# A change to a kernel

A Trainium2 kernel in raw Bass. Each change is traced through the code before it is run; then its result is given, and at the end why.

## The inputs

From the reference program:

~~~python
kernel_name = 'mk_sandwich_d2_jaxref_r8_f634f7'
~~~

The reference program's inputs, by name, type and shape:

~~~text
L0_attn_x: float32 [2, 512, 256]
L0_attn_rms_w: float32 [256]
L0_attn_wq: float32 [256, 256]
L0_attn_bq: float32 [256]
L0_attn_wk: float32 [256, 256]
L0_attn_bk: float32 [256]
L0_attn_wv: float32 [256, 256]
L0_attn_bv: float32 [256]
L0_attn_wo: float32 [256, 256]
L0_attn_bo: float32 [256]
L0_ffn_router_w: float32 [8, 256]
L0_ffn_down_w: float32 [8, 16, 256]
L0_ffn_up_w: float32 [8, 256, 16]
L1_attn_wq: float32 [256, 256]
L1_attn_wk: float32 [256, 256]
L1_attn_wv: float32 [256, 256]
L1_attn_wo: float32 [256, 256]
L1_attn_lq1: float32 [32]
L1_attn_lk1: float32 [32]
L1_attn_lq2: float32 [32]
L1_attn_lk2: float32 [32]
L1_ffn_router_w: float32 [256, 64]
L1_ffn_router_bias: float32 [64]
L1_ffn_wg: float32 [64, 256, 64]
L1_ffn_wu: float32 [64, 256, 64]
L1_ffn_wd: float32 [64, 64, 256]
L1_ffn_swg: float32 [2, 256, 256]
L1_ffn_swu: float32 [2, 256, 256]
L1_ffn_swd: float32 [2, 256, 256]
~~~

## The kernel

This version passes the check below. Parts that the changes do not touch are left out, as marked.

~~~python
import math
from contextlib import ExitStack
import numpy as np
import concourse.bass as bass
from concourse import mybir
P = 128
B, S, D = 2, 512, 256
TOK = B * S
NT = TOK // P
TB = S // P
KT = D // P
HEADS0, HD0 = 16, 16
ROT = HD0 // 2
MAPS = 16
HEADS1, HD1 = 8, 32
HH = HD1 // 2
E0, I0 = 8, 16
E1, F1, TOPK1 = 64, 64, 4
SH, HS = 2, 256
# ... lines 20 to 23 left out
SLOT = (32, 64)
DH = (ROT, HH)
GROUPS = (4, 8)
# ... lines 27 to 42 stand in the diff
        H = sb("H", [P, NT, D])
        XN = sb("XN", [P, NT, D])
        XT = sb("XT", [P, B, KT, S])
        XTall = XT[:, :, :, :]
        QK = sb("QK", [P, 2, 2 * D])
        RA = sb("RA", [P, 2 * D])
        RB = sb("RB", [P, 2 * D])
        QP0 = sb("QP0", [P, B, TB, 2 * D])
# ... lines 51 to 66 stand in the diff
        wo_sb = sb("wo_sb", [P, KT, D])
        bqkv_sb = sb("bqkv_sb", [P, 3 * D])
        bo_sb = sb("bo_sb", [P, D])
        rms_sb = sb("rms_sb", [P, KT])
        wrd_sb = sb("wrd_sb", [P, KT, E0 + E0 * I0])
        up_sb = sb("up_sb", [P, D])
# ... lines 73 to 75 left out
        rb_sb = sb("rb_sb", [P, E1])
        iota_f = sb("iota_f", [P, E1])
# ... lines 78 to 85 left out
        rs1 = sb("rs1", [P, 2, 32])
        den = sb("den", [P, HEADS0])
# ... lines 88 to 107 stand in the diff
        s_ld = sem("s_ld")
        s_x = sem("s_x")
# ... lines 110 to 112 left out
        s_dv = sem("s_dv")
        s_ac = sem("s_ac")
        s_pool = sem("s_pool")
# ... lines 116 to 120 left out
        s_xn = sem("s_xn")
# ... lines 122 to 137 left out
        s_pv = sem("s_pv")
# ... lines 139 to 142 left out
        s_ont = sem("s_ont")
        s_wo = sem("s_wo")
# ... lines 145 to 152 stand in the diff
        s_aw = sem("s_aw")
        s_awps = sem("s_awps")
# ... lines 155 to 157 left out
        s_lamd = sem("s_lamd")
        s_lame = sem("s_lame")
# ... lines 160 to 176 stand in the diff
        def slot(l, m):
            per = P // SLOT[l]
# ... lines 179 to 187 left out
        def split_parts(dv, did, settle, qp, kp, rq, rk, d):
# ... lines 189 to 193 left out
            did(dv.tensor_tensor(qp[:, :, 2 * d:3 * d], rq, qp[:, :, 0:d], ALU.subtract))
            did(dv.tensor_tensor(kp[:, :, d:2 * d], rk, kp[:, :, 0:d], ALU.subtract), s_pad)
        @block.sync
# ... lines 197 to 203 stand in the diff
            sp.dma_start(bqkv_sb[:, :], bqkv0.partition_broadcast(P)).then_inc(s_w0, 16)
            sp.dma_start(rope_sb[:, :, :, :], rope).then_inc(s_w0, 16)
            sp.dma_start(bo_sb[:, :], bo0.partition_broadcast(P)).then_inc(s_w0, 16)
            sp.dma_start(wo_sb[:, :, :], wo0.rearrange("(k p) n -> p k n", p=P)).then_inc(s_w0, 16)
            sp.dma_start(wrd_sb[:, :, :], wrd0.rearrange("(k p) n -> p k n", p=P)).then_inc(s_w0, 16)
            sp.dma_start(up_sb[:, :], up0).then_inc(s_w0, 16)
            sp.dma_start(lv_sb[:, :, :].rearrange("p a c -> p (a c)"), lvec.partition_broadcast(P)).then_inc(s_ld, 16)
            sp.dma_start(r1_sb[:, :, :], router1.rearrange("(k p) n -> p k n", p=P)).then_inc(s_ld, 16)
            sp.dma_start(rb_sb[:, :], rbias1.partition_broadcast(P)).then_inc(s_ld, 16)
            sp.wait_ge(s_qkv, NT)
# ... lines 214 to 240 stand in the diff
            sp.dma_start(out[S:TOK, :].rearrange("(t p) d -> p t d", p=P), X[:, TB:NT, :]).then_inc(s_out, 16)
            sp.wait_ge(s_out, 32)
        @block.gpsimd
# ... lines 244 to 249 stand in the diff
                pe.wait_ge(s_xn, 2 * k + b + 1)
                for kt in range(KT):
                    for i in range(TB):
                        mm = pe.transpose(bank(2 * b + kt)[:, i * P:(i + 1) * P],
                                          XN[:, b * TB + i, kt * P:(kt + 1) * P], ident[:, :])
                mm.then_inc(s_xtps, 1)
            def project(l, b, i):
# ... lines 257 to 262 left out
                for kt in range(KT):
                    mm = pe.matmul(bank(6 + i % 2)[:, 0:D], XT[:, b, kt, i * P:(i + 1) * P],
                                   wq_sb[:, kt, 2 * D:3 * D], start=(kt == 0), stop=(kt == KT - 1))
                mm.then_inc(s_qkv, 1)
            def turn_padded(l, b, i):
                c = b * TB + i
                pe.wait_ge(s_pad, l * NT + c + 1)
                for n, (q, g0) in enumerate(tunits(l)):
# ... lines 271 to 280 left out
                    mm.then_inc(s_tps, 1)
# ... lines 282 to 323 left out
            def weigh1(b, q):
# ... lines 325 to 328 left out
                G = q // 2
                for j in range(TB):
# ... lines 331 to 334 left out
                    for k in range(4):
                        pr = PR[:, (base + k) % PSLOTS, PCOL[j]:PCOL[j] + S - j * P]
                        mm = pe.matmul(bank(7)[32 * k:32 * k + 32, j * P:S], ones32[:, :], pr,
                                       start=(j == 0), stop=(j == TB - 1), tile_position=(0, 32 * k))
                mm.then_inc(s_pv, 1)
# ... lines 340 to 345 left out
            def scores_n(l, b, n):
# ... lines 347 to 350 left out
                g, row = slot(l, m)
                o = bank(3 * (n % 2), 3)
                for j in (0, 1, 3, 2):
# ... lines 354 to 357 left out
                    mm = pe.matmul(blk[:, 0:P], identb[:, :], masksb[:, 0, :], start=False, stop=True)
                mm.then_inc(s_sc, 1)
            def out_proj(l, b, i, lhs):
                c = b * TB + i
                if c >= 2:
                    pe.wait_ge((s_woe, s_woe1)[l], c - 1)
                for kt in range(KT):
# ... lines 365 to 371 stand in the diff
                turn_tokens(0, b)
            for b in range(B):
                prepare(0, b)
            for b in range(B):
                pe.wait_ge(s_tev, tcount(0, B - 1, TB - 1))
                pe.wait_ge(s_qkve, NT)
# ... lines 378 to 389 left out
                for i in range(TB):
# ... lines 391 to 393 left out
                    for g in range(4):
                        mm = pe.transpose(bank(i % 2)[:, g * P:(g + 1) * P], OT[:, g, i * P:(i + 1) * P], ident[:, :])
                    mm.then_inc(s_otps, 1)
# ... lines 397 to 402 left out
                    mm.then_inc(s_ontps, 1)
# ... lines 404 to 408 left out
            for b in range(B):
# ... lines 410 to 418 left out
                mm.then_inc(s_rd, 1)
            for b in range(B):
# ... lines 421 to 423 left out
                mm.then_inc(s_awps, 1)
                pe.wait_ge(s_awt, b + 1)
                for i in range(TB):
                    mm = pe.matmul(bank(4 + 2 * b + i // 2)[:, i % 2 * D:(i % 2 + 1) * D], RA[:, i * P:(i + 1) * P],
                                   up_sb[:, :], start=True, stop=True)
                mm.then_inc(s_up, 1)
# ... lines 430 to 436 left out
            pe.wait_ge(s_qkve1, NT)
# ... lines 438 to 445 left out
            pe.wait_ge(s_woe1, NT)
            for b in range(B):
                turn_tokens(3, b)
            for b in range(B):
                pe.wait_ge(s_xt, 6 + b + 1)
                for i in range(TB):
                    for kt in range(KT):
# ... lines 453 to 503 stand in the diff
            counts = {}
            def did(ins, s=None):
                s = s or s_ac
                ins.then_inc(s, 1)
                counts[id(s)] = counts.get(id(s), 0) + 1
                last[:] = [s, counts[id(s)]]
            def settle():
                sc.wait_ge(last[0], last[1])
# ... lines 512 to 519 left out
            def store_xt(k, b):
                sc.wait_ge(s_xtps, 2 * k + b + 1)
                for kt in range(KT):
                    ins = sc.activation(XT[:, b, kt, :], bank(2 * b + kt), ACT.Copy,
# ... lines 524 to 531 left out
            def exps(l, b):
                for n in range(MAPS):
                    c = (2 * l + b) * MAPS + n
                    sc.wait_ge(s_sc, c + 1)
                    if c >= PSLOTS:
                        sc.wait_ge(s_pv, (c - PSLOTS) // 4 + 1)
# ... lines 538 to 582 left out
            for b in range(B):
                for i in range(TB):
                    c = b * TB + i
                    sc.wait_ge(s_qkv, NT + c + 1)
                    if c >= 2:
                        sc.wait_ge(s_pad, NT + c - 1)
# ... lines 589 to 595 left out
            for b in range(B):
                for i in range(TB):
                    c = b * TB + i
                    sc.wait_ge(s_wo, NT + c + 1)
# ... lines 600 to 604 left out
            for b in range(B):
                store_xt(3, b)
# ... lines 607 to 631 stand in the diff
        def _(dv):
            last = [None, 0]
            counts = {}
            def did(ins, s=None):
                s = s or s_dv
                ins.then_inc(s, 1)
                counts[id(s)] = counts.get(id(s), 0) + 1
                last[:] = [s, counts[id(s)]]
            def settle():
                dv.wait_ge(last[0], last[1])
# ... lines 642 to 654 left out
            def add_norm(k, b):
                normalise(k, b, H, H)
                settle()
                t = slice(b * TB, (b + 1) * TB)
                did(dv.tensor_tensor(X[:, t, :], X[:, t, :], H[:, t, :], ALU.add))
# ... lines 660 to 669 stand in the diff
            did(dv.memset(KP0[:, :, :], 0.0))
            did(dv.memset(VA[:, :, :, :], 0.0))
# ... lines 672 to 766 left out
            def choose(b, E, k, lg, bias):
                src = lgs[:, :, 0:E]
                did(dv.tensor_reduce(red[:, 0:TB], lg, AX.X, ALU.max))
                if bias is not None:
                    did(dv.tensor_tensor(src, lg, bias, ALU.add))
                else:
                    did(dv.tensor_copy(src, lg))
                settle()
                did(dv.tensor_tensor(shl[:, :, 0:E], lg, red[:, 0:TB].unsqueeze(2).broadcast_to([P, TB, E]), ALU.subtract))
                for i in range(TB):
                    did(dv.max(top[:, i, :], lgs[:, i, 0:E]))
                settle()
                for i in range(TB):
                    did(dv.max_index(idx[:, i, :], top[:, i, :], lgs[:, i, 0:E]))
                settle()
                did(dv.tensor_copy(idxf[:, :, :], idx[:, :, :]))
                for n in range(k):
                    settle()
                    did(dv.tensor_tensor((oh if n == 0 else oh2)[:, :, 0:E], bc(iota_f[:, 0:E], TB),
                                         idxf[:, :, n].unsqueeze(2).broadcast_to([P, TB, E]), ALU.is_equal))
                    if n:
                        settle()
                        did(dv.tensor_tensor(oh[:, :, 0:E], oh[:, :, 0:E], oh2[:, :, 0:E], ALU.add))
# ... lines 790 to 827 left out
            for b in range(B):
                for i in range(TB):
# ... lines 830 to 839 left out
                    if c >= 2:
                        dv.wait_ge(s_tps, 2 * NT + 4 * (c - 1))
# ... lines 842 to 844 left out
            for b in range(B):
                for q in range(4):
                    dv.wait_ge(s_pv, 8 + b * 4 + q + 1)
                    G, half = q // 2, q % 2
# ... lines 849 to 861 left out
            for b in range(B):
                add_norm(5, b)
                stats(6, b, X)
# ... lines 865 to 907 stand in the diff
            for b in range(B):
                normalise(7, b, H, H)
                settle()
# ... lines 911 to 917 stand in the diff
    ang = (np.arange(S, dtype=np.float32)[:, None] * freqs[None, :]).astype(np.float64)
    cos, sin = np.cos(ang), np.sin(ang)
    even = (np.arange(ROT) % 2 == 0)[None, :]
    rope = np.stack([np.where(even, cos, sin), np.where(even, -sin, cos), cos, sin], axis=1).astype(np.float32)
    rope = np.ascontiguousarray(rope.reshape(TB, P, 4, ROT).transpose(1, 0, 2, 3))
# ... lines 923 to 939 stand in the diff
        "wqkv0": c(np.concatenate([a["L0_attn_wq"], a["L0_attn_wk"], a["L0_attn_wv"]], axis=1)),
        "bqkv0": c(np.concatenate([a["L0_attn_bq"], a["L0_attn_bk"], a["L0_attn_bv"]])),
        "wo0": c(a["L0_attn_wo"]), "bo0": c(a["L0_attn_bo"]),
        "wrd0": c(np.concatenate([a["L0_ffn_router_w"].T, a["L0_ffn_down_w"].reshape(E0 * I0, D).T], axis=1)),
        "up0": c(a["L0_ffn_up_w"].transpose(0, 2, 1).reshape(E0 * I0, D)),
        "wqkv1": c(np.concatenate([a["L1_attn_wq"].T, a["L1_attn_wk"].T, a["L1_attn_wv"].T], axis=1)),
# ... lines 946 to 952 stand in the diff
    from concourse.bass_utils import run_bass_kernel_spmd
    arrays = {**layouts({k: np.asarray(v) for k, v in inputs.items()}), **constants()}
# ... lines 955 to 961 stand in the diff
~~~

## The check

Each version is built for the chip and then run in the instruction-level simulator with its race detector on. The run must end, and the outputs must be finite and agree with the reference within bounds. A version can fail by a data race, a semaphore race, a deadlock, NaN or inf, wrong values, a read of memory that it has not written, or a refusal by the build. The simulator fills memory that was never written with NaN and refuses most reads of bytes that still belong to an earlier tile.

## Change 1, to the kernel above

~~~diff
--- before.py
+++ after.py
@@ -27,16 +27,23 @@
 PCOL = [0, 512, 1024, 896]
 PW = 1280
 PSLOTS = 6
-PAIRS = E1 // 2 + SH * HS // P
-RING = 4
-def build(nc, x, rms_w, wqkv0, bqkv0, wo0, bo0, wrd0, up0, wqkv1, wo1, lvec, router1, rbias1, wmoe,
-          rope, ident_in, mask_in, out, comb_dram):
-    f32, f32r, bf16, u32 = mybir.dt.float32, mybir.dt.float32r, mybir.dt.bfloat16, mybir.dt.uint32
+NSB = SH * HS // P
+NTILE = -(-(TOK * TOPK1 + E1 * (P - 1)) // P // 8) * 8
+U = 8
+LAG_GU, LAG_TA, LAG_D = 1, 3, 5
+NBODY = NTILE // U
+MAGIC = 12582912.0
+def build(nc, x, rms_w, wqkv0, bqkv0, wo0, bo0, wrd0, up0, wqkv1, wo1, lvec, router1, rbias1, wgu1, wd1,
+          wsgu, wsd, rope, ident_in, mask_in, before_in, out, h_dram, y_dram):
+    f32, f32r, bf16, f16 = mybir.dt.float32, mybir.dt.float32r, mybir.dt.bfloat16, mybir.dt.float16
+    u32, i32 = mybir.dt.uint32, mybir.dt.int32
     ALU, ACT, AX = mybir.AluOpType, mybir.ActivationFunctionType, mybir.AxisListType
     ctx = ExitStack()
     with ctx:
         def sb(name, shape, dt=f32):
             return ctx.enter_context(nc.sbuf_tensor(name, shape, dt))
+        def at(name, offset, shape, dt):
+            return nc.alloc_sbuf_tensor_at(name, shape, dt, offset=offset)
         def sem(name):
             return ctx.enter_context(nc.semaphore(name))
         X = sb("X", [P, NT, D])
@@ -51,16 +58,19 @@
         KP0 = sb("KP0", [P, 2, 2 * D])
         QKP1 = QP0[:, :, :, :].rearrange("p b t c -> p b (t c)").rearrange(
             "p r (a c) -> p r a c", a=2)
-        QT = sb("QT", [P, B, 8, S], f32r)
-        KTr = sb("KTr", [P, B, 8, S], f32r)
+        arena = sb("arena", [P, 3 * 8192])
+        base = nc.lookup_mloc(arena).addr
+        QT = at("QT", base, [P, B, 8, S], f32r)
+        KTr = at("KTr", base + 4 * 8192, [P, B, 8, S], f32r)
+        PR = at("PR", base + 8 * 8192, [P, PSLOTS, PW], f32)
+        WGU = arena[:, 0:E1 * KT * P]
+        WD = arena[:, E1 * KT * P:E1 * KT * P + E1 // 2 * D]
         VA = sb("VA", [P, NT, HEADS0, 32])
         V1 = VA[:, :, :, :].rearrange("p t h c -> p t (h c)")[:, :, 0:D]
-        PR = sb("PR", [P, PSLOTS, PW])
         OT = sb("OT", [P, 4, S])
         ones32 = sb("ones32", [P, 32])
         ident = sb("ident", [P, P])
         identb = sb("identb", [P, P], bf16)
-        masks = sb("masks", [P, 2, P])
         masksb = sb("masksb", [P, 2, P], bf16)
         rope_sb = sb("rope_sb", [P, TB, 4, ROT])
         wq_sb = sb("wq_sb", [P, KT, 3 * D])
@@ -88,20 +98,56 @@
         lgs = sb("lgs", [P, TB, E1])
         shl = sb("shl", [P, TB, E1])
         exl = sb("exl", [P, TB, E1])
-        oh = sb("oh", [P, TB, E1])
-        oh2 = sb("oh2", [P, TB, E1])
+        oh = sb("oh", [P, TB, E0])
+        oh2 = sb("oh2", [P, TB, E0])
         top = sb("top", [P, TB, 8])
         idx = sb("idx", [P, TB, 8], u32)
         idxf = sb("idxf", [P, TB, 8])
         red = sb("red", [P, 2 * TB])
         eps_sb = sb("eps_sb", [P, 2])
         NA, NB = RA, RB
-        ringW = PR[:, 0:3, :].rearrange("p a c -> p (a c)")[:, 0:RING * 768].rearrange(
-            "p (r c) -> p r c", r=RING)
-        combB = QP0[:, :, :, :].rearrange("p b t c -> p (b t c)").rearrange("p (r c) -> p r c", r=4)
-        act = OT[:, 0:2, :]
-        act2 = OT[:, 2:4, :]
-        combT = QK[:, :, :].rearrange("p a c -> p (a c)")
+        q0 = QP0[:, :, :, :].rearrange("p b t c -> p (b t c)")
+        XG = q0[:, 0:U * D].rearrange("p (r c) -> p r c", r=U)
+        XGT = q0[:, U * D:U * D + 4 * D].rearrange("p (r c) -> p r c", r=4)
+        Y = q0[:, U * D + 4 * D:U * D + 8 * D].rearrange("p (r c) -> p r c", r=4)
+        kf = KP0[:, :, :].rearrange("p r c -> p (r c)")
+        A = kf[:, 0:4 * P].rearrange("p (r c) -> p r c", r=4)
+        AT = kf[:, 4 * P:8 * P].rearrange("p (r c) -> p r c", r=4)
+        SG = up_sb[:, :].rearrange("p (r c) -> p r c", r=4)
+        vf = VA[:, :, :, :].rearrange("p t h c -> p (t h c)")
+        OH = vf[:, 0:NT * TOPK1 * E1].rearrange("p (t k e) -> p t k e", t=NT, k=TOPK1)
+        PRD = vf[:, NT * TOPK1 * E1:2 * NT * TOPK1 * E1].rearrange("p (t k e) -> p t k e", t=NT, k=TOPK1)
+        NC = NT * TOPK1
+        LO1 = vf[:, NC * E1:2 * NC * E1].bitcast(f16).rearrange("p (n c) -> p n c", n=NC)
+        HI1 = wq_sb[:, :, :].rearrange("p k c -> p (k c)").bitcast(f16).rearrange(
+            "p (n c) -> p n c", n=NC)
+        WSGU = H[:, :, :].rearrange("p t c -> p (t c)").rearrange("p (n c) -> p n c", n=NSB)
+        WSD = QK[:, :, :].rearrange("p a c -> p (a c)").rearrange("p (n c) -> p n c", n=NSB)
+        SACT = [OT[:, 2 * (n % 2):2 * (n % 2) + 2, :].rearrange("p a c -> p (a c)") if n < 2 else
+                XN[:, 4 * (n % 2):4 * (n % 2) + 4, :].rearrange("p a c -> p (a c)") for n in range(NSB)]
+        MKF = kf[:, 4 * P:8 * P].rearrange("p (t e) -> p t e", e=E1)
+        MK = sb("MK", [P, NT, E1], bf16)
+        before = sb("before", [P, P], bf16)
+        onesb = sb("onesb", [P, P], bf16)
+        ones64 = sb("ones64", [P, E1])
+        iota16 = sb("iota16", [P, P], f16)
+        iotaf = RA[:, P:2 * P]
+        tokid = sb("tokid", [P, NT])
+        tile_no = sb("tile_no", [P, 1])
+        tcnt = bqkv_sb[:, 0:4 * E1].rearrange("p (a e) -> p a e", a=4)
+        slotf = sb("slotf", [P, NC])
+        hi = sb("hi", [P, NC])
+        lo = sb("lo", [P, NC])
+        wk = sb("wk", [P, NC])
+        wsum = sb("wsum", [P, 2 * NT])
+        slotu = sb("slotu", [P, NC], u32)
+        tok_of = sb("tok_of", [P, NTILE], u32)
+        ecol = sb("ecol", [P, 2])
+        ediag = sb("ediag", [P, P], bf16)
+        erow = bqkv_sb[:, 4 * E1:4 * E1 + 2 * NTILE].rearrange("p (a t) -> p a t", a=2)
+        odd = sb("odd", [P, 2, NTILE])
+        TABG = sb("TABG", [1, NTILE + 2 * U], i32)
+        TABW = sb("TABW", [1, NTILE + 2 * U], i32)
         PSUM = ctx.enter_context(nc.psum_tensor("PSUM", [P, 8, 512], f32))
         def bank(n, k=1):
             return PSUM[:, n:n + k, :].rearrange("p a c -> p (a c)")
@@ -145,8 +191,6 @@
         s_woe = sem("s_woe")
         s_qkve1 = sem("s_qkve1")
         s_woe1 = sem("s_woe1")
-        s_ones = sem("s_ones")
-        s_g1 = sem("s_g1")
         s_rd = sem("s_rd")
         s_lmax = sem("s_lmax")
         s_ex = sem("s_ex")
@@ -160,17 +204,34 @@
         s_rt = sem("s_rt")
         s_rte = sem("s_rte")
         s_rex = sem("s_rex")
-        s_comb = sem("s_comb")
-        s_cps = sem("s_cps")
-        s_cT = sem("s_cT")
-        s_cd = sem("s_cd")
-        s_wr = [sem(f"s_wr{r}") for r in range(RING)]
+        s_oh = sem("s_oh")
+        s_rank = sem("s_rank")
+        s_ediag = sem("s_ediag")
+        s_eps = sem("s_eps")
+        s_hot = sem("s_hot")
+        s_tok = sem("s_tok")
+        s_idx = sem("s_idx")
+        s_hd = sem("s_hd")
+        s_wgu = sem("s_wgu")
+        s_wd = sem("s_wd")
+        s_ws = sem("s_ws")
         s_gu = sem("s_gu")
         s_sg = sem("s_sg")
         s_gt = sem("s_gt")
-        s_dn = sem("s_dn")
-        s_yT = sem("s_yT")
-        s_yps = sem("s_yps")
+        s_gx = [sem(f"s_gx{r}") for r in range(U)]
+        s_tx = sem("s_tx")
+        s_xe = sem("s_xe")
+        s_gup = sem("s_gup")
+        s_sgs = sem("s_sgs")
+        s_a = sem("s_a")
+        s_ta = sem("s_ta")
+        s_ate = sem("s_ate")
+        s_d = sem("s_d")
+        s_ye = sem("s_ye")
+        s_st = [sem(f"s_st{r}") for r in range(4)]
+        s_yg = [sem(f"s_yg{r}") for r in range(U)]
+        s_sd = sem("s_sd")
+        s_mx = sem("s_mx")
         s_fin = sem("s_fin")
         s_out = sem("s_out")
         block = ctx.enter_context(nc.Block())
@@ -197,7 +258,8 @@
         def _(sp):
             sp.dma_start(X[:, 0:TB, :], x[0:S, :].rearrange("(t p) d -> p t d", p=P)).then_inc(s_x, 16)
             sp.dma_start(ident[:, :], ident_in).then_inc(s_ld, 16)
-            sp.dma_start(masks[:, :, :], mask_in).then_inc(s_ld, 16)
+            sp.dma_start(RB[:, 0:2 * P].rearrange("p (a c) -> p a c", a=2), mask_in).then_inc(s_ld, 16)
+            sp.dma_start(RA[:, 0:P], before_in).then_inc(s_ld, 16)
             sp.dma_start(X[:, TB:NT, :], x[S:TOK, :].rearrange("(t p) d -> p t d", p=P)).then_inc(s_x, 16)
             sp.dma_start(rms_sb[:, :], rms_w).then_inc(s_w0, 16)
             sp.dma_start(wq_sb[:, :, :], wqkv0.rearrange("(k p) n -> p k n", p=P)).then_inc(s_w0, 16)
@@ -214,27 +276,27 @@
             sp.dma_start(wq_sb[:, :, :], wqkv1.rearrange("(k p) n -> p k n", p=P)).then_inc(s_w1, 16)
             sp.wait_ge(s_wo, NT)
             sp.dma_start(wo_sb[:, :, :], wo1.rearrange("(k p) n -> p k n", p=P)).then_inc(s_w1o, 16)
-            sp.wait_ge(s_cT, 2)
-            sp.wait_ge(s_ones, 1)
-            sp.dma_start(comb_dram[0:E1, :], combT[0:E1, :]).then_inc(s_cd, 16)
-            sp.dma_start(comb_dram[E1:2 * PAIRS, :], H[0:2 * PAIRS - E1, 0:4, :].rearrange("p t c -> p (t c)")).then_inc(s_cd, 16)
-            sp.wait_ge(s_cd, 32)
-            wblk = wmoe.rearrange("(a r) p c -> a r p c", r=RING)
-            cblk = comb_dram.rearrange("(a r h) t -> a r h t", r=RING, h=2)
-            def load(it, r, first):
-                if not first:
-                    sp.wait_ge(s_dn, 2 * RING * it + 2 * (r - RING + 1))
-                at = it if first else bass.ds(it, 1)
-                w = wblk[at, r] if first else wblk[at, r].rearrange("a p c -> p (a c)")
-                sp.dma_start(ringW[:, r, :], w).then_inc(s_wr[r], 16)
-                for h in range(2):
-                    row = cblk[at, r, h] if first else cblk[at, r, h].rearrange("a t -> (a t)")
-                    sp.dma_start(combB[64 * h:64 * h + 64, r, :], row.partition_broadcast(64)).then_inc(s_wr[r], 16)
-            for r in range(RING):
-                load(0, r, True)
-            with sp.Fori(1, PAIRS // RING) as it:
-                for r in range(RING):
-                    load(it, r, False)
+            sp.wait_ge(s_pv, 16)
+            for n in range(4):
+                e = slice(16 * n, 16 * (n + 1))
+                sp.dma_start(WGU[:, n * 4096:(n + 1) * 4096].rearrange("p (e c) -> p e c", e=16),
+                             wgu1[e, :, :].rearrange("e p c -> p e c")).then_inc(s_wgu, 16)
+            sp.wait_ge(s_xn, 7)
+            sp.dma_start(h_dram[0:S, :].rearrange("(t p) d -> p t d", p=P), XN[:, 0:TB, :]).then_inc(s_hd, 16)
+            sp.wait_ge(s_xn, 8)
+            sp.dma_start(WSGU, wsgu.rearrange("n p c -> p n c")).then_inc(s_ws, 16)
+            sp.dma_start(WSD, wsd.rearrange("n p c -> p n c")).then_inc(s_ws, 16)
+            sp.dma_start(h_dram[S:TOK, :].rearrange("(t p) d -> p t d", p=P), XN[:, TB:NT, :]).then_inc(s_hd, 16)
+            for n in range(2):
+                sp.dma_start(WD[:, n * 4096:(n + 1) * 4096].rearrange("p (e c) -> p e c", e=16),
+                             wd1[16 * n:16 * (n + 1), :, :].rearrange("e p c -> p e c")).then_inc(s_wd, 16)
+            def store(i, m, row):
+                sp.wait_ge(s_ye, i + 1)
+                sp.dma_start(row, Y[:, m % 4, :]).then_inc(s_st[m % 4], 16)
+            y_rows = y_dram.rearrange("(j m p) d -> j m p d", m=U, p=P)
+            with sp.Fori(0, NBODY) as j:
+                for m in range(U):
+                    store(U * j + m, m, y_rows[bass.ds(j, 1), m].rearrange("a p d -> (a p) d"))
             sp.wait_ge(s_fin, 1)
             sp.dma_start(out[0:S, :].rearrange("(t p) d -> p t d", p=P), X[:, 0:TB, :]).then_inc(s_out, 16)
             sp.wait_ge(s_fin, 2)
@@ -244,6 +306,38 @@
         def _(pool):
             pool.iota(iota_f[:, :], [[1, E1]], base=0, channel_multiplier=0,
                       allow_small_or_imprecise_dtypes=True).then_inc(s_pool, 1)
+            pool.iota(iotaf[:, :], [[1, P]], base=0, channel_multiplier=0,
+                      allow_small_or_imprecise_dtypes=True).then_inc(s_pool, 1)
+            pool.iota(tokid[:, :], [[P, NT]], base=0, channel_multiplier=1,
+                      allow_small_or_imprecise_dtypes=True).then_inc(s_pool, 1)
+            pool.iota(tile_no[:, :], [[1, 1]], base=0, channel_multiplier=1,
+                      allow_small_or_imprecise_dtypes=True).then_inc(s_pool, 1)
+            def shared_gate(n):
+                for h in range(2):
+                    pool.wait_ge(s_sg, 2 * n + h + 1)
+                    sact = SACT[n][:, h * S:(h + 1) * S]
+                    pool.tensor_tensor(sact, sact, (RA, RB)[h][:, :], ALU.mult).then_inc(s_gt, 1)
+            for n in range(NSB - 1):
+                shared_gate(n)
+            pool.wait_ge(s_hd, 32)
+            pool.wait_ge(s_idx, 1)
+            for i in range(NTILE):
+                if i == U:
+                    shared_gate(NSB - 1)
+                if i >= U:
+                    pool.wait_ge(s_tx, i - U + 1)
+                pool.indirect_dma_start(out=XG[:, i % U, :], out_offset=None, in_=h_dram,
+                                        in_offset=bass.IndirectOffsetOnAxis(ap=tok_of[:, i:i + 1], axis=0)
+                                        ).then_inc(s_gx[i % U], 16)
+            pool.wait_ge(s_tx, NTILE)
+            for r in range(4):
+                pool.wait_ge(s_st[r], 16 * NTILE // 4)
+            for n in range(NC):
+                if n >= U:
+                    pool.wait_ge(s_mx, n - U + 1)
+                pool.indirect_dma_start(out=XG[:, n % U, :], out_offset=None, in_=y_dram,
+                                        in_offset=bass.IndirectOffsetOnAxis(ap=slotu[:, n:n + 1], axis=0)
+                                        ).then_inc(s_yg[n % U], 16)
         @block.tensor
         def _(pe):
             def turn_tokens(k, b):
@@ -365,7 +459,7 @@
                     mm = pe.matmul(bank(4 + i % 2)[:, 0:D], lhs(kt), wo_sb[:, kt, :],
                                    start=(kt == 0), stop=(kt == KT - 1))
                 mm.then_inc(s_wo, 1)
-            pe.wait_ge(s_ld, 80)
+            pe.wait_ge(s_ld, 96)
             pe.wait_ge(s_w0, 128)
             pe.wait_ge(s_const, 1)
             for b in range(B):
@@ -453,51 +547,101 @@
                         mm = pe.matmul(bank(4 + b)[:, i * E1:(i + 1) * E1], XT[:, b, kt, i * P:(i + 1) * P],
                                        r1_sb[:, kt, :], start=(kt == 0), stop=(kt == KT - 1))
                 mm.then_inc(s_rt, 1)
-            for b in range(B):
-                pe.wait_ge(s_comb, b + 1)
-                for i in range(TB):
-                    mm = pe.transpose(bank(6 + b)[0:E1, i * P:(i + 1) * P], exl[:, i, :], ident[:, :])
-                mm.then_inc(s_cps, 1)
-            pe.wait_ge(s_cT, 2)
-            pe.wait_ge(s_rte, B)
-            def gate_up(n, r, h):
-                for part in range(2):
+            def shared_up(n):
+                if n == 0:
+                    pe.wait_ge(s_ws, 32)
+                for h in range(2):
+                    if n:
+                        pe.wait_ge(s_sg, 2 * n + h - 1)
+                    for part in range(2):
+                        for kt in range(KT):
+                            w0 = (part * KT + kt) * P
+                            mm = pe.matmul(bank(2 * h + part), WSGU[:, n, w0:w0 + P], XT[:, h, kt, :],
+                                           start=(kt == 0), stop=(kt == KT - 1))
+                    mm.then_inc(s_gu, 1)
+            shared_up(0)
+            pe.wait_ge(s_oh, B)
+            for c in range(NT):
+                o = bank(6)[:, c * E1:(c + 1) * E1]
+                pe.matmul(o, before[:, :], MK[:, c, :], start=True, stop=(c == 0))
+                for c2 in range(c):
+                    pe.matmul(o, onesb[:, :], MK[:, c2, :], start=False, stop=(c2 == c - 1))
+            for c in range(NT):
+                mm = pe.matmul(bank(7)[:, 0:E1], onesb[:, :], MK[:, c, :], start=(c == 0), stop=(c == NT - 1))
+            mm.then_inc(s_rank, 1)
+            shared_up(1)
+            pe.wait_ge(s_ediag, 1)
+            pe.matmul(bank(7)[:, 0:P], onesb[:, :], ediag[:, :], start=True, stop=True).then_inc(s_eps, 1)
+            shared_up(2)
+            for n in range(NC):
+                if n % (NC // 2) == 0:
+                    pe.wait_ge(s_hot, n // (NC // 2) + 1)
+                mm = pe.matmul(bank(5)[:, 0:NTILE], LO1[:, n, :], HI1[:, n, 0:NTILE], start=(n == 0), stop=(n == NC - 1))
+            mm.then_inc(s_tok, 1)
+            shared_up(3)
+            def loads(j):
+                vals = []
+                for tab, top in ((TABG, (E1 - 1) * KT * P), (TABW, (E1 // 2 - 1) * D)):
+                    for q in range(U // 4):
+                        _, v = nc.values_load_multi_w_load_instructions(
+                            tab[0:1, bass.ds(U * j + 4 * q, 4)], engines=[mybir.EngineType.PE], min_val=0, max_val=top,
+                            skip_runtime_bounds_check_because="the expert is at most 63")
+                        vals += v
+                return vals[0:U], vals[U:2 * U]
+            def step(i, m, gu, wd):
+                fixed = isinstance(i, int)
+                def has(lag):
+                    return not fixed or 0 <= i - lag < NTILE
+                def wait(s, value):
+                    if not fixed or value > 0:
+                        pe.wait_ge(s, value)
+                if has(0):
+                    pe.wait_ge(s_gx[m], 2 * i - 2 * m + 16)
+                    wait(s_xe, i - 1)
                     for kt in range(KT):
-                        w0 = (part * KT + kt) * P
-                        mm = pe.matmul(bank(2 * h + part), ringW[:, r, w0:w0 + P], XT[:, h, kt, :],
-                                       start=(kt == 0), stop=(kt == KT - 1))
-                mm.then_inc(s_gu, 1)
-            def down(r, h, start, stop):
-                for half in range(2):
-                    mm = pe.matmul(bank(4 + 2 * h + half), ringW[:, r, 512 + half * P:512 + (half + 1) * P],
-                                   act[:, h, :], start=start, stop=stop, skip_group_check=True)
-                mm.then_inc(s_dn, 1)
-            def blocks(it, r, first):
-                n = RING * it
-                for h in range(2):
-                    if not (first and r == 0):
-                        pe.wait_ge(s_gt, 2 * (n + r) + h - 1)
-                    if h == 0:
-                        pe.wait_ge(s_wr[r], 48 * it + 48)
-                    gate_up(n, r, h)
-                if not (first and r == 0):
-                    for h in range(2):
-                        pe.wait_ge(s_gt, 2 * (n + r) + h - 1)
-                        down((r - 1) % RING, h, first and r == 1, False)
-            for r in range(RING):
-                blocks(0, r, True)
-            with pe.Fori(1, PAIRS // RING) as it:
-                for r in range(RING):
-                    blocks(it, r, False)
-            for h in range(2):
-                pe.wait_ge(s_gt, 2 * PAIRS - 1 + h)
-                down(RING - 1, h, False, True)
-            pe.wait_ge(s_yT, 4)
+                        mm = pe.transpose(bank(m % 2)[:, kt * P:(kt + 1) * P], XG[:, m, kt * P:(kt + 1) * P], ident[:, :])
+                    mm.then_inc(s_tx, 1)
+                if has(LAG_D):
+                    t, r = i - LAG_D, (m - LAG_D) % 4
+                    pe.wait_ge(s_ate, t + 1)
+                    wait(s_ye, t - 1)
+                    pe.matmul(bank(6 + r % 2)[:, 0:D], AT[:, r, :], WD[:, bass.ds(wd[m], D)],
+                              start=True, stop=True).then_inc(s_d, 1)
+                if has(LAG_GU):
+                    t, r = i - LAG_GU, (m - LAG_GU) % 4
+                    pe.wait_ge(s_xe, t + 1)
+                    wait(s_a, t - 1)
+                    for kt in range(KT):
+                        mm = pe.matmul(bank(2 + r % 2)[:, 0:P], XGT[:, r, kt * P:(kt + 1) * P],
+                                       WGU[:, bass.ds(gu[m] + kt * P, P)], start=(kt == 0), stop=(kt == KT - 1))
+                    mm.then_inc(s_gup, 1)
+                if has(LAG_TA):
+                    t, r = i - LAG_TA, (m - LAG_TA) % 4
+                    pe.wait_ge(s_a, t + 1)
+                    wait(s_ate, t - 1)
+                    pe.transpose(bank(4 + r % 2)[:, 0:P], A[:, r, :], ident[:, :]).then_inc(s_ta, 1)
+            pe.wait_ge(s_wgu, 64)
+            pe.wait_ge(s_wd, 32)
+            pe.wait_ge(s_idx, 1)
+            pe.wait_ge(s_sg, 2 * NSB)
+            gu, wd = loads(0)
+            for m in range(U):
+                step(m, m, gu, wd)
+            with pe.Fori(1, NBODY) as j:
+                gu, wd = loads(j)
+                for m in range(U):
+                    step(U * j + m, m, gu, wd)
+            gu, wd = loads(NBODY)
+            for m in range(LAG_D):
+                step(NTILE + m, m, gu, wd)
+            pe.wait_ge(s_ye, NTILE)
+            pe.wait_ge(s_gt, 2 * NSB)
             for c in range(NT):
-                for half in range(2):
-                    mm = pe.transpose(bank(c // 2)[:, (c % 2) * D + half * P:(c % 2) * D + (half + 1) * P],
-                                      OT[:, 2 * (c // TB) + half, c % TB * P:(c % TB + 1) * P], ident[:, :])
-                mm.then_inc(s_yps, 1)
+                for n in range(NSB):
+                    mm = pe.matmul(bank(c // 2)[:, c % 2 * D:(c % 2 + 1) * D], SACT[n][:, c * P:(c + 1) * P], WSD[:, n, :],
+                                   start=(n == 0), stop=(n == NSB - 1))
+                if c % 2:
+                    mm.then_inc(s_sd, 1)
         @block.scalar
         def _(sc):
             last = [None, 0]
@@ -607,25 +751,35 @@
             for g in range(B):
                 sc.wait_ge(s_rte, g + 1)
                 did(sc.activation(exl[:, :, :], shl[:, :, :], ACT.Exp), s_rex)
-                sc.wait_ge(s_cps, g + 1)
-                did(sc.activation(combT[0:E1, g * S:(g + 1) * S], bank(6 + g)[0:E1, :], ACT.Copy), s_cT)
-            def silus(it, r):
-                n = RING * it
+            for n in range(NSB):
                 for h in range(2):
-                    sc.wait_ge(s_gu, 2 * (n + r) + h + 1)
-                    if isinstance(n, int) and n + r == 0:
-                        pass
-                    else:
-                        sc.wait_ge(s_gt, 2 * (n + r) + h - 1)
-                    sc.activation(act2[:, h, :], bank(2 * h), ACT.Silu).then_inc(s_sg, 1)
-            for r in range(RING):
-                silus(0, r)
-            with sc.Fori(1, PAIRS // RING) as it:
-                for r in range(RING):
-                    silus(it, r)
-            sc.wait_ge(s_dn, 2 * PAIRS)
-            for k in range(4):
-                did(sc.activation(OT[:, k, :], bank(4 + k), ACT.Copy), s_yT)
+                    sc.wait_ge(s_gu, 2 * n + h + 1)
+                    if n:
+                        sc.wait_ge(s_gt, 2 * n + h - 1)
+                    did(sc.activation((RA, RB)[h][:, :], bank(2 * h), ACT.Silu))
+                    if n == 2 and h == 0:
+                        sc.wait_ge(s_hd, 32)
+                    did(sc.activation(SACT[n][:, h * S:(h + 1) * S], bank(2 * h + 1), ACT.Copy), s_sg)
+            def step(i, m):
+                fixed = isinstance(i, int)
+                def wait(s, value):
+                    if not fixed or value > 0:
+                        sc.wait_ge(s, value)
+                if not fixed or i < NTILE:
+                    sc.wait_ge(s_tx, i + 1)
+                    wait(s_gup, i - 3)
+                    sc.activation(XGT[:, m % 4, :], bank(m % 2)[:, 0:D], ACT.Copy).then_inc(s_xe, 1)
+                if not fixed or i >= 1:
+                    r = (m - 1) % 4
+                    sc.wait_ge(s_gup, i)
+                    wait(s_a, i - 4)
+                    sc.activation(SG[:, r, :], bank(2 + r % 2)[:, 0:F1], ACT.Silu).then_inc(s_sgs, 1)
+            for m in range(U):
+                step(m, m)
+            with sc.Fori(1, NBODY) as j:
+                for m in range(U):
+                    step(U * j + m, m)
+            step(NTILE, 0)
             for b in range(B):
                 rstd_of(7, b)
         @block.vector
@@ -660,10 +814,17 @@
                 settle()
             def bc(ap, n):
                 return ap.unsqueeze(1).broadcast_to([P, n, ap.shape[-1]])
-            dv.wait_ge(s_ld, 80)
+            dv.wait_ge(s_ld, 96)
             did(dv.tensor_copy(identb[:, :], ident[:, :]))
-            did(dv.tensor_copy(masksb[:, :, :], masks[:, :, :]))
+            did(dv.tensor_copy(masksb[:, :, :], RB[:, 0:2 * P].rearrange("p (a c) -> p a c", a=2)))
+            did(dv.tensor_copy(before[:, :], RA[:, 0:P]))
             did(dv.memset(ones32[:, :], 1.0))
+            did(dv.memset(onesb[:, :], 1.0))
+            did(dv.memset(ones64[:, :], 1.0))
+            did(dv.memset(TABG[:, :], 0))
+            did(dv.memset(TABW[:, :], 0))
+            dv.wait_ge(s_pool, 4)
+            did(dv.tensor_copy(iota16[:, :], iotaf[:, :]))
             did(dv.memset(eps_sb[:, 0:1], EPS))
             did(dv.memset(eps_sb[:, 1:2], HH * RMS_EPS1))
             did(dv.memset(QP0[:, :, :, :], 0.0))
@@ -865,43 +1026,131 @@
             for b in range(B):
                 normalise(6, b, X, XN, s_xn)
             for b in range(B):
+                t = slice(b * TB, (b + 1) * TB)
                 dv.wait_ge(s_rt, b + 1)
+                lg = bank(4 + b)[:, 0:TB * E1].rearrange("p (i e) -> p i e", e=E1)
                 if b:
-                    dv.wait_ge(s_cps, b)
-                lg = bank(4 + b)[:, 0:TB * E1].rearrange("p (i e) -> p i e", e=E1)
-                settle()
-                choose(b, E1, TOPK1, lg, bc(rb_sb[:, :], TB))
-                did(dv.memset(red[:, TB:2 * TB], 0.0), s_rte)
+                    dv.wait_ge(s_rex, b)
+                settle()
+                choose(b, E1, 0, lg, bc(rb_sb[:, :], TB))
+                settle()
+                did(dv.tensor_tensor(OH[:, t, :, :], iota_f[:, :].unsqueeze(1).unsqueeze(1).broadcast_to([P, TB, TOPK1, E1]),
+                                     idxf[:, :, 0:TOPK1].unsqueeze(3).broadcast_to([P, TB, TOPK1, E1]), ALU.is_equal), s_rte)
+                settle()
+                with nc.allow_low_precision(reason="zeros and ones"):
+                    did(dv.tensor_reduce(MK[:, t, :], OH[:, t, :, :].rearrange("p t k e -> p t e k"), AX.X, ALU.add), s_oh)
                 dv.wait_ge(s_rex, b + 1)
                 settle()
-                did(dv.tensor_tensor(oh[:, :, :], oh[:, :, :], exl[:, :, :], ALU.mult))
-                settle()
-                did(dv.tensor_reduce(red[:, 0:TB], oh[:, :, :], AX.X, ALU.add))
-                settle()
-                did(dv.reciprocal(red[:, TB:2 * TB], red[:, 0:TB]))
-                settle()
-                did(dv.tensor_tensor(exl[:, :, :], oh[:, :, :],
-                                     red[:, TB:2 * TB].unsqueeze(2).broadcast_to([P, TB, E1]), ALU.mult), s_comb)
-            did(dv.memset(H[:, 0:4, :], 1.0), s_ones)
-            def gated(it, r):
-                n = RING * it
-                for h in range(2):
-                    if h == 0:
-                        dv.wait_ge(s_wr[r], 48 * it + 48)
-                    dv.wait_ge(s_sg, 2 * (n + r) + h + 1)
-                    dv.tensor_tensor(act2[:, h, :], act2[:, h, :], combB[:, r, h * S:(h + 1) * S], ALU.mult).then_inc(s_g1, 1)
-                    dv.wait_ge(s_g1, 2 * (n + r) + h + 1)
-                    if not (isinstance(n, int) and n + r == 0):
-                        dv.wait_ge(s_dn, 2 * (n + r) + h - 1)
-                    dv.tensor_tensor(act[:, h, :], act2[:, h, :], bank(2 * h + 1), ALU.mult).then_inc(s_gt, 1)
-            for r in range(RING):
-                gated(0, r)
-            with dv.Fori(1, PAIRS // RING) as it:
-                for r in range(RING):
-                    gated(it, r)
-            for c in range(0, NT, 2):
-                dv.wait_ge(s_yps, c + 2)
-                did(dv.tensor_copy(H[:, c:c + 2, :].rearrange("p t c -> p (t c)"), bank(c // 2)))
+                did(dv.tensor_tensor(PRD[:, t, :, :], OH[:, t, :, :],
+                                     exl[:, :, :].unsqueeze(2).broadcast_to([P, TB, TOPK1, E1]), ALU.mult))
+                settle()
+                did(dv.tensor_reduce(wk[:, b * TB * TOPK1:(b + 1) * TB * TOPK1].rearrange("p (t k) -> p t k", k=TOPK1),
+                                     PRD[:, t, :, :], AX.X, ALU.add))
+            dv.wait_ge(s_rank, 1)
+            did(dv.tensor_scalar(tcnt[:, 0, :], bank(7)[:, 0:E1], (P - 1) / 2, 1.0 / P, ALU.add, ALU.mult))
+            settle()
+            did(dv.tensor_scalar(tcnt[:, 0, :], tcnt[:, 0, :], MAGIC, None, ALU.add))
+            settle()
+            did(dv.tensor_scalar(tcnt[:, 0, :], tcnt[:, 0, :], -MAGIC, None, ALU.add))
+            settle()
+            did(dv.tensor_tensor_scan(tcnt[:, 1, :], ones64[:, :], tcnt[:, 0, :], 0.0, ALU.mult, ALU.add))
+            settle()
+            did(dv.tensor_tensor(tcnt[:, 2, :], tcnt[:, 1, :], tcnt[:, 0, :], ALU.subtract))
+            did(dv.tensor_scalar(tcnt[:, 3, :], tcnt[:, 1, :], tile_no[:, 0:1], None, ALU.is_le))
+            settle()
+            did(dv.tensor_reduce(ecol[:, 0:1], tcnt[:, 3, :], AX.X, ALU.add))
+            did(dv.tensor_scalar(tcnt[:, 2, :], tcnt[:, 2, :], float(P), None, ALU.mult))
+            settle()
+            did(dv.tensor_scalar(ecol[:, 1:2], ecol[:, 0:1], float(E1 - 1), None, ALU.min))
+            settle()
+            did(dv.tensor_scalar(ediag[:, :], ident[:, :], ecol[:, 1:2], None, ALU.mult), s_ediag)
+            rank = bank(6).rearrange("p (t e) -> p t e", e=E1)
+            did(dv.tensor_tensor(MKF, rank, bc(tcnt[:, 2, :], NT), ALU.add))
+            settle()
+            did(dv.tensor_tensor(PRD, OH, MKF.unsqueeze(2).broadcast_to([P, NT, TOPK1, E1]), ALU.mult))
+            settle()
+            did(dv.tensor_reduce(slotf[:, :].rearrange("p (t k) -> p t k", k=TOPK1), PRD, AX.X, ALU.add))
+            settle()
+            did(dv.tensor_scalar(hi[:, :], slotf[:, :], -(P - 1) / 2, 1.0 / P, ALU.add, ALU.mult))
+            settle()
+            did(dv.tensor_scalar(hi[:, :], hi[:, :], MAGIC, None, ALU.add))
+            settle()
+            did(dv.tensor_scalar(hi[:, :], hi[:, :], -MAGIC, None, ALU.add))
+            settle()
+            did(dv.scalar_tensor_tensor(out=lo[:, :], in0=hi[:, :], scalar=-float(P), in1=slotf[:, :],
+                                        op0=ALU.mult, op1=ALU.add))
+            did(dv.tensor_copy(slotu[:, :], slotf[:, :]))
+            settle()
+            for n in range(NC):
+                did(dv.tensor_scalar(LO1[:, n, :], iota16[:, :], lo[:, n:n + 1], None, ALU.is_equal))
+                did(dv.tensor_scalar(HI1[:, n, 0:NTILE], iota16[:, 0:NTILE], hi[:, n:n + 1],
+                                     tokid[:, n // TOPK1:n // TOPK1 + 1], ALU.is_equal, ALU.mult),
+                    s_hot if n % (NC // 2) == NC // 2 - 1 else None)
+            dv.wait_ge(s_eps, 1)
+            did(dv.tensor_copy(erow[:, 0, :], bank(7)[:, 0:NTILE]))
+            settle()
+            did(dv.tensor_scalar(erow[:, 1, :], erow[:, 0, :], -0.5, 0.5, ALU.add, ALU.mult))
+            settle()
+            did(dv.tensor_scalar(erow[:, 1, :], erow[:, 1, :], MAGIC, None, ALU.add))
+            settle()
+            did(dv.tensor_scalar(erow[:, 1, :], erow[:, 1, :], -MAGIC, None, ALU.add))
+            settle()
+            did(dv.scalar_tensor_tensor(out=odd[:, 1, :], in0=erow[:, 1, :], scalar=-2.0, in1=erow[:, 0, :],
+                                        op0=ALU.mult, op1=ALU.add))
+            did(dv.tensor_scalar(TABG[:, LAG_GU:LAG_GU + NTILE], erow[0:1, 0, :], float(KT * P), None, ALU.mult))
+            did(dv.tensor_scalar(TABW[:, LAG_D:LAG_D + NTILE], erow[0:1, 1, :], float(D), None, ALU.mult))
+            settle()
+            did(dv.tensor_scalar(odd[:, 0, :], odd[:, 1, :], -1.0, 1.0, ALU.mult, ALU.add))
+            dv.wait_ge(s_tok, 1)
+            did(dv.tensor_copy(tok_of[:, :], bank(5)[:, 0:NTILE]), s_idx)
+            did(dv.tensor_reduce(wsum[:, 0:NT], wk[:, :].rearrange("p (t k) -> p t k", k=TOPK1), AX.X, ALU.add))
+            settle()
+            did(dv.reciprocal(wsum[:, NT:2 * NT], wsum[:, 0:NT]))
+            settle()
+            w3 = wk[:, :].rearrange("p (t k) -> p t k", k=TOPK1)
+            did(dv.tensor_tensor(w3, w3, wsum[:, NT:2 * NT].unsqueeze(2).broadcast_to([P, NT, TOPK1]), ALU.mult))
+            def step(i, m):
+                fixed = isinstance(i, int)
+                def has(lag):
+                    return not fixed or 0 <= i - lag < NTILE
+                def wait(s, value):
+                    if not fixed or value > 0:
+                        dv.wait_ge(s, value)
+                if has(LAG_D):
+                    t, r = i - LAG_D, (m - LAG_D) % 4
+                    dv.wait_ge(s_d, t + 1)
+                    wait(s_st[r], 4 * (i - m) + 16 * ((m - LAG_D) // 4))
+                    dv.tensor_copy(Y[:, r, :], bank(6 + r % 2)[:, 0:D]).then_inc(s_ye, 1)
+                if has(LAG_TA):
+                    t, r = i - LAG_TA, (m - LAG_TA) % 4
+                    dv.wait_ge(s_ta, t + 1)
+                    wait(s_d, t - 3)
+                    dv.tensor_copy(AT[:, r, :], bank(4 + r % 2)[:, 0:P]).then_inc(s_ate, 1)
+                if has(LAG_GU):
+                    t, r = i - LAG_GU, (m - LAG_GU) % 4
+                    dv.wait_ge(s_sgs, t + 1)
+                    wait(s_ta, t - 3)
+                    for half in range(2):
+                        par = odd[:, half, t:t + 1] if fixed else odd[:, half, bass.ds(t, 1)]
+                        ins = dv.scalar_tensor_tensor(out=A[:, r, half * F1:(half + 1) * F1], in0=SG[:, r, :], scalar=par,
+                                                      in1=bank(2 + r % 2)[:, F1:2 * F1], op0=ALU.mult, op1=ALU.mult)
+                    ins.then_inc(s_a, 1)
+            for m in range(U):
+                step(m, m)
+            with dv.Fori(1, NBODY) as j:
+                for m in range(U):
+                    step(U * j + m, m)
+            for m in range(LAG_D):
+                step(NTILE + m, m)
+            for n in range(NC):
+                c = n // TOPK1
+                dv.wait_ge(s_yg[n % U], 16 * (n // U + 1))
+                if n % TOPK1 == 0:
+                    dv.wait_ge(s_sd, c // 2 + 1)
+                settle()
+                did(dv.scalar_tensor_tensor(out=H[:, c, :], in0=XG[:, n % U, :], scalar=wk[:, n:n + 1],
+                                            in1=bank(c // 2)[:, c % 2 * D:(c % 2 + 1) * D] if n % TOPK1 == 0 else H[:, c, :],
+                                            op0=ALU.mult, op1=ALU.add), s_mx)
             settle()
             for b in range(B):
                 stats(7, b, H)
@@ -911,7 +1160,7 @@
                 t = slice(b * TB, (b + 1) * TB)
                 did(dv.tensor_tensor(X[:, t, :], X[:, t, :], H[:, t, :], ALU.add), s_fin)
 _ORDER = ["x", "rms_w", "wqkv0", "bqkv0", "wo0", "bo0", "wrd0", "up0", "wqkv1", "wo1", "lvec", "router1", "rbias1",
-          "wmoe", "rope", "ident_in", "mask_in"]
+          "wgu1", "wd1", "wsgu", "wsd", "rope", "ident_in", "mask_in", "before_in"]
 def constants():
     j = np.arange(ROT, dtype=np.float32)
     freqs = (10000.0 ** (j.astype(np.float64) * (-2.0 / HD0))).astype(np.float32)
@@ -923,17 +1172,15 @@
     a = np.arange(P)
     keyq = np.where(a[None, :] >= a[:, None], 0.0, NEG).astype(np.float32)
     return {"rope": rope, "ident_in": np.eye(P, dtype=np.float32),
+            "before_in": (a[:, None] < a[None, :]).astype(np.float32),
             "mask_in": np.ascontiguousarray(np.stack([keyq, keyq.T], axis=1))}
 def layouts(a):
     c = np.ascontiguousarray
     wg, wu, wd = a["L1_ffn_wg"], a["L1_ffn_wu"], a["L1_ffn_wd"]
-    def inner(w):
-        return w.reshape(E1 // 2, 2, KT, P, F1).transpose(0, 3, 2, 1, 4).reshape(E1 // 2, P, KT * P)
+    def experts(w):
+        return w.reshape(E1, KT, P, F1).transpose(0, 2, 1, 3)
     def shared(w):
-        return w.reshape(SH, KT, P, HS // P, P).transpose(0, 3, 2, 1, 4).reshape(SH * HS // P, P, KT * P)
-    gate = np.concatenate([inner(wg), shared(a["L1_ffn_swg"])])
-    up = np.concatenate([inner(wu), shared(a["L1_ffn_swu"])])
-    down = np.concatenate([wd.reshape(E1 // 2, P, D), a["L1_ffn_swd"].reshape(SH * HS // P, P, D)])
+        return w.reshape(SH, KT, P, HS // P, P).transpose(0, 3, 2, 1, 4).reshape(NSB, P, KT * P)
     return {
         "x": c(a["L0_attn_x"].reshape(TOK, D)),
         "rms_w": c(a["L0_attn_rms_w"].reshape(KT, P).T),
@@ -946,7 +1193,10 @@
         "wo1": c(a["L1_attn_wo"].T),
         "lvec": c(np.concatenate([a["L1_attn_lq1"], a["L1_attn_lk1"], a["L1_attn_lq2"], a["L1_attn_lk2"]])),
         "router1": c(a["L1_ffn_router_w"]), "rbias1": c(a["L1_ffn_router_bias"]),
-        "wmoe": c(np.concatenate([gate, up, down], axis=2)),
+        "wgu1": c(np.concatenate([experts(wg), experts(wu)], axis=3).reshape(E1, P, KT * P)),
+        "wd1": c(wd.reshape(E1 // 2, P, D)),
+        "wsgu": c(np.concatenate([shared(a["L1_ffn_swg"]), shared(a["L1_ffn_swu"])], axis=2)),
+        "wsd": c(a["L1_ffn_swd"].reshape(NSB, P, D)),
     }
 def kernel(**inputs):
     import concourse.bacc as bacc
@@ -955,7 +1205,8 @@
     nc = bacc.Bacc("TRN2", target_bir_lowering=False, num_devices=1)
     aps = [nc.dram_tensor(f"in_{n}", arrays[n].shape, mybir.dt.float32, kind="ExternalInput").ap() for n in _ORDER]
     out = nc.dram_tensor("out_x", (TOK, D), mybir.dt.float32, kind="ExternalOutput").ap()
-    comb_dram = nc.dram_tensor("comb_rows", (2 * PAIRS, TOK), mybir.dt.float32).ap()
-    build(nc, *aps, out, comb_dram)
+    h_dram = nc.dram_tensor("tokens", (TOK, D), mybir.dt.float32).ap()
+    y_dram = nc.dram_tensor("expert_outputs", (NTILE * P, D), mybir.dt.float32).ap()
+    build(nc, *aps, out, h_dram, y_dram)
     r = run_bass_kernel_spmd(nc, [{f"in_{n}": arrays[n] for n in _ORDER}], core_ids=[0])
     return r.results[0]["out_x"].reshape(B, S, D)
~~~

### Trace

1. The diff, in order.
   - Constants: NSB=4, NTILE, U=8, lags 1, 3, 5. RING and PAIRS go.
   - SBUF: `arena` [P, 24576] carries QT, KTr and PR, later WGU and WD. `masks` goes, and oh/oh2 shrink to E0.
   - Views: XG, XGT, Y in QP0; A, AT, MKF in KP0; SG in up_sb; OH, PRD, LO1 in VA; HI1 in wq_sb; WSGU in H; WSD in QK; SACT in OT and XN; tcnt and erow in bqkv_sb. Small new tensors follow.
   - Semaphores: s_gx, s_yg (8 each), s_st (4) and single ones.
   - sync: mask and `before` through RB/RA, weight loads, token store, y stores.
   - gpsimd: iotas, shared gates, gathers.
   - PE, ACT, DVE: shared expert, ranking, tile loop, final mix.
   - Host: layouts and two DRAM tensors.

2. Sizes. TOK*TOPK1 + 64*127 = 12224; over 128, rounded up, 96; NTILE=96, NBODY=12. WGU is 64*256=16384 floats, exactly QT+KTr. WD is 8192 floats and PR (7680) lies inside that third. XG 2048 + XGT 1024 + Y 1024 = QP0's 4096. OH 2048 + PRD 2048 = VA's 4096. HI1 takes 3072 f16 from 1536 floats, 32 rows of 96. erow ends at 448 of 768. All views fit.

3. Does SBUF hold it? New tensors: MK 1024; before, onesb, ones64, iota16, ediag 1280; slotf, hi, lo, wk 512; slotu 128; tok_of 384; odd 768; TABG, TABW 896; others 108: 5100 bytes. The arena adds 2048; masks and oh/oh2 return 2816. Growth is 4332. The printed tensors add to about 210.3 KB against the 212,992 bytes that the Trainium skill's SBUF page leaves after the descriptor scratch. Lines 73 to 75 and 78 to 85 hold unprinted tensors, so this total stays open by about 2 KB.

4. Startup. s_ld receives ident, mask, before, lv, r1, rb: 6*16=96, matching both waits. `before` uses RA[:,0:128] and iotaf RA[:,128:256], disjoint. DVE copies all three scratch regions before its later work, and s_pool reaches 4 from four iotas.

5. Can WGU overwrite live QT/KTr? `sp.wait_ge(s_pv, 16)` counts 8 groups per layer; the last weigh1 comes after all scores on PE, whose matmuls complete in program order per the Trainium skill's TensorE page. WD and WSGU wait for s_xn 8, after add_norm's read of H. SACT[2] writes XN only after `sc.wait_ge(s_hd, 32)`, both halves of the token store. Closed.

6. Routing. OH marks four distinct experts. The exclusive rank is `before` plus earlier chunks, in bank 6. Tile counts: (1+63.5)/128=0.504 gives 1, (128+63.5)/128=1.496 gives 1, 129 gives 2. The scan gives inclusive sums, and `is_le` against the partition number counts finished experts. ediag holds at most 63, exact in bf16. hi: slot 127 gives 0.496 to 0, slot 128 gives 0.504 to 1. Token ids reach 1023, exact in f16. Unused slots become token 0, which exists in h_dram. LO1 reuses PRD only after slotf's reduce and several settles.

7. Does exl or shl get overwritten early? For b=1 DVE waits s_rex 1 before choose; ACT writes exl again at s_rte 2, which follows DVE's PRD read for b=0 and a settle. The smaller oh is not touched with k=0. Closed.

8. Banks before the loop. Shared_up uses 0 to 3, routing 4 and 5, rank 6, totals and eps 7, tokens 5. Shared_up(1), h=0 waits s_sg 1, h=1 waits 2. Bank 7 is rewritten after s_ediag, which follows the totals read. Bank 5 is rewritten after s_hot, later than lg's last read. Rank groups run one after another, so each `start=True` clears only bits of finished groups.

9. Shared gates for a cycle: ACT n=3 needs s_gt 5 and 6, supplied by pool gates 0 to 2 before the gather loop. PE then needs s_sg 8 from ACT. Gate 3 comes at i=8, and the gate itself waits only for s_sg 7 and 8. RA and RB have no ACT writer after n=3. No cycle.

10. Tables. TABG index i holds tile i-1, TABW tile i-5, matching the lags. The last loads cover 96 to 103 of 112, memset to zero. DVE settles after TABG/TABW and before s_idx, which PE awaits. Offsets peak at 16128 and 7936, inside WGU and WD. `odd` selects the half of A that meets the right 64 rows of a WD pair.

11. Tile loop, first trips. i=0: s_gx[0]≥16, transpose into bank 0. i=1: GU of tile 0 waits s_xe 1. i=3: TA of tile 0 waits s_a 1. i=5: D of tile 0 waits s_ate 1. Middle, i=40: s_gx[0]≥2*40+16=96, the sixth gather; s_xe≥39 frees bank 0 from tile 38. GU t=39, s_a≥38 frees tile 37's bank 3. D t=35, s_ye≥34 frees bank 7 from tile 33. Last: i=100 does D of tile 95, and ACT's step(96,0) does silu of 95 with r=3.

12. Rings. XGT: s_gup≥i-3 frees tile i-4. SG: s_a≥i-4 frees tile i-5, its predecessor in the slot. A, AT use s_ta and s_d at t-3. Y: i=40, r=(0-5)%4=3, wait 4*40+16*(-2)=128, the eight stores of slot 3 before t=35. Exact; a full multiple of 16, one DMA in flight per semaphore.

13. Is there a wait cycle? PE step i needs DVE's A(i-3), AT(i-5), Y(i-7), all in DVE step i-2, which needs only PE step i-2 and ACT step i-2. ACT step i copies after PE's transpose, and PE's GU(i-1) needs ACT step i-1. DVE reads bank 2/3 only after s_sgs, and PE refills a bank only after s_a, with ACT's next read behind s_gup, so ACT and DVE do not meet there. The order progresses.

14. Mix. Pool awaits s_tx 96 and each s_st at 384=16*24, so XG is free and y_dram complete. Gather n waits s_mx n-7. DVE waits 16*(n//8+1), and s_sd c//2+1 comes after the odd half, so its bank is closed. The n%4==0 term starts H from shared output; the others read H after a settle. H's old WSGU has been read by then.

15. Operands. GpSimd touches SBUF and DRAM only; each scalar_tensor_tensor has one PSUM input; PSUM is written by PE alone. The tensor patterns have at most three free dims, and the low-precision reduce is wrapped. Register-indexed `odd` and 16 loaded PE values rest on builder capacity, which the Trainium skill does not state.

16. Weighing. Races, counts and values close. The riskiest new access is WGU over QT/KTr, closed by `sp.wait_ge(s_pv, 16)`. What remains is SBUF space and a builder refusal, neither shown by the printed lines. The forecast is that the version passes.

Verdict before the run: it passes the check (chance of passing: 80 in 100).

### Result

The version passed the check.

## Why change 1 passed

A near version failed with a data race:

~~~text
RaceCondition: Single-core race (core 0)
WRITE(RA) without proper synchronization with prior op WRITE(RA) which is Activation instruction #226, but this WRITE is only synchronized with Activation instructions through #225.
Prior Instruction I-3949 : ACT Activation wait:S[s_gu]>=1 out=[dt.float32@RA_set:[[512, 128], [1, 512]]] in=[dt.float32@PSUM_set:[[4096, 128], [1, 512]], 0, 1, 0] func=ActivationFunctionType.Silu  update:S[s_sg]++1
Current Instruction I-5041 : DVE TensorTensor out=[dt.float32@RA_set:[[512, 128], [1, 512]]] in=[dt.float32@PSUM_set+3072:[[4096, 128], [1, 512]], dt.float32@bqkv_sb_set+128:[[768, 128], [0, 8], [1, 64]]] op=AluOpType.add  update:S[s_dv]++1
~~~

From that version to this one (the hunks that bear on the fault; 4 others are left out):

~~~diff
--- before.py
+++ after.py
@@ -126,5 +126,5 @@
         SACT = [OT[:, 2 * (n % 2):2 * (n % 2) + 2, :].rearrange("p a c -> p (a c)") if n < 2 else
                 XN[:, 4 * (n % 2):4 * (n % 2) + 4, :].rearrange("p a c -> p (a c)") for n in range(NSB)]
-        MKF = RA[:, :].rearrange("p (t e) -> p t e", e=E1)
+        MKF = kf[:, 4 * P:8 * P].rearrange("p (t e) -> p t e", e=E1)
         MK = sb("MK", [P, NT, E1], bf16)
         before = sb("before", [P, P], bf16)
@@ -544,5 +553,5 @@
                 for h in range(2):
                     if n:
-                        pe.wait_ge(s_gt, 2 * n + h - 1)
+                        pe.wait_ge(s_sg, 2 * n + h - 1)
                     for part in range(2):
                         for kt in range(KT):
@@ -1097,8 +1110,4 @@
             w3 = wk[:, :].rearrange("p (t k) -> p t k", k=TOPK1)
             did(dv.tensor_tensor(w3, w3, wsum[:, NT:2 * NT].unsqueeze(2).broadcast_to([P, NT, TOPK1]), ALU.mult))
-            for n in range(NSB):
-                for h in range(2):
-                    dv.wait_ge(s_sg, 2 * n + h + 1)
-                    did(dv.tensor_tensor(SACT[n][:, h * S:(h + 1) * S], (RA, RB)[h][:, :], bank(2 * h + 1), ALU.mult), s_gt)
             def step(i, m):
                 fixed = isinstance(i, int)
~~~

The place most easily broken is the scratch for `did(dv.tensor_tensor(MKF, rank, bc(tcnt[:, 2, :], NT), ALU.add))`. At that point ACT may already be writing RA: Silu of shared block 0 waits only for `s_gu` 1, and the DVE has not waited on any Silu of the shared blocks. The near version had `MKF = RA[:, :]`. The message names exactly this pair: Activation I-3949 waits `S[s_gu]>=1`, writes RA and increments `s_sg`. TensorTensor I-5041 writes RA from PSUM+3072 (bank 6, the rank) plus tcnt.

The new line `MKF = kf[:, 4 * P:8 * P]` puts the scratch in KP0's upper half. In the tail it shares those bytes only with AT, which the DVE itself writes after the PRD read of MKF has been settled. The deciding rule, from the message and the code, is that two engines' writes to the same bytes need a wait between them.

Not run: the near version also looks like a deadlock behind the race. Its PE waited `s_gt` in `shared_up(1)`, before the `s_eps` matmul, while its DVE gave `s_gt` only after `dv.wait_ge(s_eps, 1)`. The PE now waits `s_sg`, and the DVE gate block is gone.

On a chip. No chip run of this version is shown, and a pass in the simulator leaves that open.

The trace in hindsight. The forecast was right. Steps 9 and 13 closed the wait cycles, and their counts hold. Step 13 is false where it says that the DVE step "needs only PE step i-2 and ACT step i-2": it also waits for `s_st`, from the sync engine's stores of earlier Y tiles. Each of those stores waits only for `s_ye`, so no cycle follows. The trace never tested MKF: step 1 only lists it under KP0, and step 9 looks at RA's ACT writers for a cycle, not at DVE scratch against the Silu. Step 16 called the WGU load the riskiest access, although the near run failed on the rank scratch. Step 15 is false where it says "each scalar_tensor_tensor has one PSUM input": those for `lo` and `odd`, and the mix for n % 4 other than 0, have none; at most one is true. Step 3 rested on left-out tensors, step 5 partly on left-out score lines. The pass settles the doubts about SBUF space and register-indexed operands for the build and simulator.

To carry over. When work on another engine is moved earlier and a buffer is shared as scratch, list every engine that reads or writes those bytes in the same phase, and check that a wait orders each pair in which one writes. Here that was RA, between the ACT Silu and the DVE rank sum.
